# A change to a kernel

A Trainium2 kernel in raw Bass. Each change is traced through the code before it is run; then its result is given, and at the end why.

## The inputs

From the reference program:

~~~python
kernel_name = 'mk_gnn_preln_d2_gnn_r8_7b52c6'
~~~

The reference program's inputs, by name, type and shape:

~~~text
x: float32 [6250, 128]
src: int32 [100000]
dst: int32 [100000]
edge_attr_128: float32 [100000, 128]
L0_gnn_W1_nbr: float32 [128, 128]
L0_gnn_W1_root: float32 [128, 128]
L0_gnn_b1: float32 [128]
L0_gnn_W2_nbr: float32 [128, 128]
L0_gnn_W2_root: float32 [128, 128]
L0_gnn_b2: float32 [128]
L1_gnn_W: float32 [256, 384]
L1_gnn_b: float32 [256]
L1_gnn_gamma: float32 [256]
L1_gnn_beta: float32 [256]
~~~

## The kernel

This version passes the check below. Parts that the changes do not touch are left out, as marked.

~~~python
import concourse.bass as bass
from concourse import mybir
from contextlib import ExitStack
def build_gnn(nc, x, src_cols, dst_cols, src_rows, dst_rows, edge_t, w1n, w1r, w2n, w2r, b1, b2,
              wab, wc, lb, gamma_beta, out, edges):
    F32, BF16, I32, I16 = mybir.dt.float32, mybir.dt.bfloat16, mybir.dt.int32, mybir.dt.int16
    ALU = mybir.AluOpType
    ACT = mybir.ActivationFunctionType
    AX = mybir.AxisListType
    ds = bass.ds
    P = 128
    NP, F = x.shape
    NT = NP // P
    NB = 7
    NI = NT // NB
    GT = 4
    GE = GT * P
    NG = edge_t.shape[0]
    TILES = NG * GT
    E = edges
    FULL = -(-E // P)
    MISSED = 16 * (TILES - FULL)
    assert 0 <= MISSED < 16 * GT
    SL = 4
    ITER = NG // SL
    H2 = 2 * F
    MW = F + 4
    WT = 8
    JOBS = TILES // WT
# ... lines 30 to 41 left out
    MID = 15
    MIDS = FIRST // PER
# ... lines 44 to 73 stand in the diff
    SPLIT = 2 * len(PARTS)
    MOVED = [PAIRS + 2, PAIRS + 1]
# ... lines 76 to 79 left out
    Q_ORDER = [4, 5, 6, 0, 1, 2, 3]
    QB = 3
# ... lines 82 to 91 stand in the diff
    EARLY = NG - LATE
    assert FIRST % PER == 0 and PER % SD == 0 and MID * RZ >= SCAT + RZ and MID + MIDS < DITER
    assert SG == 2 * PAIRS * Z1 + ZN * ZG and ZN < NT
    HALF = NG // 2
    ctx = ExitStack()
    with ctx:
        def sb(name, shape, dt=F32):
            return ctx.enter_context(nc.sbuf_tensor(name, shape, dt))
        def dram(name, shape, dt=F32):
            return nc.dram_tensor(name, shape, dt).ap()
        def sem(name):
            return ctx.enter_context(nc.semaphore(name))
        h_tab = [dram("h0_tab", (NP, F)), dram("h1_tab", (NP, F))]
        p_tab = dram("p_tab", (NP, H2))
        z_tab = dram("z_tab", (NG, P, 2 * GE))
        m_tab = dram("m_tab", (SG * GE, MW))
        win_tab = dram("win_tab", (NG,), I32)
# ... lines 109 to 115 stand in the diff
        Q = sb("Q", [P, 3, NT, H2], BF16)
        stats = sb("stats", [P, 2, NG, 6])
        src_i = sb("src_i", [P, TILES], I32)
        src_f = sb("src_f", [P, TILES])
        dst_f = sb("dst_f", [P, TILES])
# ... lines 121 to 129 left out
        iota = sb("iota", [P, F])
# ... lines 131 to 134 left out
        wneg = sb("wneg", [P, NT])
# ... lines 136 to 138 left out
        words3 = sb("words3", [1, ITEMS], I32)
        rounds = sb("rounds", [1, 1], I32)
# ... lines 141 to 144 left out
        ARENA = 11776
        arena = sb("arena", [P, ARENA])
        q_space = Q[:].rearrange("p a b c -> p (a b c)").bitcast(F32)
        def carve(space, at, *shape, dt=F32):
            n = 1
            for d in shape:
                n *= d
            w = n if dt in (F32, I32) else n // 2
            assert at + w <= space.shape[1], (at, w)
            v = space[:, at:at + w]
            if dt != F32:
                v = v.bitcast(dt)
            if len(shape) == 2:
                v = v.rearrange("p (a b) -> p a b", a=shape[0])
            elif len(shape) == 3:
                v = v.rearrange("p (a b c) -> p a b c", a=shape[0], b=shape[1])
            return v, at + w
        AGG, _ = carve(arena, 0, NT, F + 1)
        ht_all, _ = carve(arena, 0, NT, F)
# ... lines 164 to 170 left out
        dr16, a = carve(q_space, a, 2, GE, dt=I16)
        dst_i, a = carve(q_space, a, TILES, dt=I32)
        gmn_i, a = carve(q_space, a, 2, dt=I32)
        gmx_i, a = carve(q_space, a, 2, dt=I32)
# ... lines 175 to 184 stand in the diff
        hs, a = carve(q_space, a, F)
        hst, a = carve(q_space, a, F)
# ... lines 187 to 201 left out
        o_s, a = carve(q_space, a, 2, NB * F)
        stats_flat = stats[:].rearrange("p a b c -> p (a b c)")
# ... lines 204 to 210 stand in the diff
        src_key, b = carve(q_space, b, DT)
        slot_dst, b = carve(q_space, b, ITEMS)
# ... lines 213 to 216 left out
        low_iota, b = carve(q_space, b, P, dt=I16)
        hot_iota_i, b = carve(q_space, a, HW, dt=I32)
        wide_dst, at_arena = carve(arena, at_arena, DT)
        slot_n, b = carve(q_space, b, 2 * GT, SPAN)
        tile_i, b = carve(q_space, b, 2, 2 * GT, dt=I32)
        tile_n, b = carve(q_space, b, 3, 2 * GT)
        span_row, at_arena = carve(arena, at_arena, DT + 1)
        word_lo, at_arena = carve(arena, at_arena, DG, dt=I32)
        word_hi, at_arena = carve(arena, at_arena, DG, dt=I32)
        assert at_arena <= ARENA - GT * MW
        item_lo, b = carve(q_space, b, ITEMS, dt=I32)
        item_hi, b = carve(q_space, b, ITEMS, dt=I32)
        x_space = X[:].rearrange("p a b -> p (a b)")
        prow_h, h = carve(H[:].rearrange("p a b -> p (a b)"), 0, SL * GT, H2)
        oht, _ = carve(H[:].rearrange("p a b -> p (a b)"), h, OD, GE, dt=BF16)
        h_parts = []
        for space, at, v0, v1 in ((x_space, 0, 0, 32), (stats_flat, TILES, 32, 40), (q_space, parts_o, 40, NT)):
            view, _ = carve(space, at, v1 - v0, HPW, dt=BF16)
# ... lines 235 to 239 left out
        def conv_row(s, k):
# ... lines 241 to 243 left out
        def item_sums(par):
            return A1 if par else A0
# ... lines 246 to 248 left out
        mrow_s, _ = carve(stats_flat, 0, 2, GT, MW)
# ... lines 250 to 254 left out
        outs, _ = carve(q_space, 0, NI, NB * F)
# ... lines 256 to 258 left out
        core_s, _ = carve(stats_flat, 2 * GT * MW, 2, GE)
        core = [core_h[:, q, :] for q in range(SL)] + [core_s[:, q, :] for q in range(2)] + [dst_f[:, 0:GE], WAB[:]]
        PS = ctx.enter_context(nc.psum_tensor("PS", [P, 8, 512], F32))
# ... lines 262 to 266 left out
        def bc(ap, n):
            return ap.unsqueeze(2).to_broadcast([ap.shape[0], ap.shape[1], n])
# ... lines 269 to 280 left out
        ln_sems.var, ln_sems.root, ln_sems.scaled = sem("ln_var"), sem("ln_root"), sem("ln_scaled")
        in_idx, in_x, in_w = sem("in_idx"), ring("in_x", (NI + 1) // 2), sem("in_w")
        iota_done, consts = sem("iota_done"), sem("consts")
        natural_ready = sem("natural_ready")
        natural_stored, words_in = sem("natural_stored"), sem("words_in")
        wait_done = sem("wait_done")
        tiles_ready, tiles_in = sem("tiles_ready"), sem("tiles_in")
# ... lines 288 to 294 left out
        rows_landed = ring("rows_landed", RP)
        dn = Sems()
        dn.part, dn.rest = ring("split_part", 3), ring("split_rest", 2)
        dn.hot_ready, dn.built, dn.evicted = sem("dense_hot_ready"), sem("dense_built"), sem("dense_evicted")
        dn.final, dn.acc_taken, dn.acc_half = sem("dense_final"), sem("dense_acc_taken"), sem("dense_acc_half")
        dn.acc_ready, dn.acc_summed = sem("dense_acc_ready"), sem("dense_acc_summed")
        dn.moved = ring("dense_counts_moved", 2)
        wide = Sems()
        wide.ready, wide.copied = sem("wide_ready"), sem("wide_copied")
        wide.landed, wide.used = sem("wide_landed"), sem("wide_used")
        group_done, product = sem("conv_group_done"), sem("node_product")
        root = Sems()
        root.staged = sem("root_staged")
        root.turned, root.lhs, root.product, root.done = (
            sem("root_turned"), sem("root_lhs"), sem("root_product"), sem("root_done"))
        conv, node = [], []
# ... lines 311 to 324 left out
        pq.turned, pq.evicted, pq.product = sem("pq_turned"), sem("pq_evicted"), sem("pq_product")
# ... lines 326 to 337 left out
        p1.done, p1.stats_done = sem("pass1_done"), sem("pass1_stats_done")
        p1.edges_landed, p1.z_stored = ring("pass1_edges_landed", SL), ring("pass1_z_stored", SL)
        norm = Sems()
        norm.var, norm.root = sem("norm_var"), sem("norm_root")
        norm.ready = sem("norm_ready")
# ... lines 343 to 349 left out
        sg.row_in, sg.hot_ready, sg.sums_zeroed = ring("sum_row_in", MR), sem("sum_hot_ready"), sem("sum_zeroed")
# ... lines 351 to 353 left out
        def stepper(eng, s, base=0):
            n = [0]
            def step(ins):
                n[0] += 1
                ins.then_inc(s, 1)
                eng.wait_ge(s, base + n[0])
            step.n = n
            return step
        def windows(eng, g, words=words):
# ... lines 363 to 409 left out
        def sorted_of(d, s):
# ... lines 411 to 414 left out
            elif isinstance(d, Mid):
                k = d.k
# ... lines 417 to 427 stand in the diff
                else:
                    with eng.Fori(b0, b1) as b:
                        for s in range(2 * CS):
                            slot(1, s, b)
                if b0 == 0:
                    extra()
            for s in range(END):
                slot(2, s, 0)
        def iteration(part, s, b):
            return (0, b * 2 + (1 + s // CS), CITER - 1)[part]
        def parity(part, s):
            return 0 if part != 1 else (s // CS + 1) % 2
# ... lines 440 to 449 stand in the diff
        def root_job(part, s, b):
# ... lines 451 to 458 stand in the diff
        def back(i, s, n):
# ... lines 460 to 481 left out
        def halves(c, n, first=False):
# ... lines 483 to 499 left out
        def _(sp):
# ... lines 501 to 509 left out
            def store_h(ready, k, tab):
                for i in range(NI):
                    sp.wait_ge(ready, i + 1)
                    sp.dma_start(rows_of(tab, i), H[:, i * NB:(i + 1) * NB, :]).then_inc(k.stored, 16)
            store_h(ln.source, ln, h_tab[0])
            sp.wait_ge(natural_ready, 2)
            sp.dma_start(dst16_tab.rearrange("(p c) e -> p c e", c=2), dr16[0:HALF]).then_inc(natural_stored, 16)
            sp.dma_start(win_tab.rearrange("(p c) -> p c", c=2), gw_i[0:HALF]).then_inc(natural_stored, 16)
            sp.wait_ge(natural_stored, 32)
            sp.dma_start(words[:], win_tab.rearrange("(a g) -> a g", a=1)).then_inc(words_in, 16)
# ... lines 520 to 544 stand in the diff
            for q in range(2):
                sp.wait_ge(dn.moved[q], 16 * MOVED[q])
            store_h(node[0].h_ready, node[0], h_tab[1])
# ... lines 548 to 640 left out
        def _(pool):
            nc.gpsimd.iota(iota_i[:], pattern=[[1, F]], base=0, channel_multiplier=0).then_inc(iota_done, 1)
# ... lines 643 to 649 stand in the diff
            pool.wait_ge(consts, 1)
# ... lines 651 to 653 left out
            def gather_all(table, row, freed, before, landed, first):
                depth = len(landed)
                for g in range(first, NG):
                    if table is not p_tab and g == MIDDLE:
                        pool.wait_ge(wide.ready, 1)
                        with pool.Fori(0, wide_rounds(pool)) as x:
                            pool.wait_ge(wide.used, tick(pool, wides))
                            nc.gpsimd.tensor_copy(wide_col, src_i[:, ds(x, 1)]).then_inc(wide.copied, 1)
                            pool.wait_ge(wide.copied, pool.snap(wides, min_val=1, max_val=2 * DT))
                            pool.sem_inc(wait_done, 1)
                            nc.gpsimd.indirect_dma_start(wide_row, None, table,
                                                         bass.IndirectOffsetOnAxis(wide_col, 0)
                                                         ).then_inc(wide.landed, 16)
                    s = (g - first) % depth
                    if table is p_tab and SL <= g < RP:
                        last = (g - SL + 1) * GT * H2 // F - 1
                        pool.wait_ge(pq.product, CP + len(SUBS) * (Q_ORDER.index(last // NB) + 1))
                    if g >= first + depth:
                        pool.wait_ge(freed, before + g - first - depth + 1)
                        pool.sem_inc(wait_done, 1)
                    for t in range(g * GT, min((g + 1) * GT, FULL)):
                        k = t - g * GT
                        nc.gpsimd.indirect_dma_start(row(s, k), None, table,
                                                     bass.IndirectOffsetOnAxis(src_i[:, t:t + 1], 0)
# ... lines 678 to 688 stand in the diff
            pool.wait_ge(p1.done, NG + SL)
# ... lines 690 to 694 left out
            pool.wait_ge(srt.pos_ready, JOBS + 1)
# ... lines 696 to 704 left out
        def _(act):
# ... lines 706 to 719 left out
            for c in range(2):
# ... lines 721 to 733 left out
                def first_part(p):
# ... lines 735 to 739 left out
                    nc.scalar.copy(part_of(v0, v1)[:, :, 0:F], H[:, v0:v1, :]).then_inc(dn.part[0], 1)
                def later_part(p, j):
                    v0, v1 = PARTS[p]
                    act.wait_ge(dn.rest[j - 1], p + DONE_P[c])
# ... lines 744 to 757 stand in the diff
                        ins = nc.scalar.copy(acc_deg[:, 0:1], PS[:, 4, 3 * F:3 * F + 1])
                    return ins
                def load_counts(m, par):
                    act.dma_start(item_sums(par).rearrange("p v t -> p (v t)"), square(count_tab, m)
# ... lines 762 to 777 stand in the diff
                        nc.scalar.copy(hist[0:NT, ds(js * WT, WT)], PS[0:NT, 6, 0:WT]).then_inc(srt.hist_taken, 1)
# ... lines 779 to 796 stand in the diff
                            first_part(p + 1)
                        later_part(p, 2)
                    if part > 0 and u == slots_of(part) - 2:
                        act.wait_ge(dn.final, m + (2 + c * ITEMS))
                        act.wait_ge(dn.acc_summed, m + c * ITEMS)
# ... lines 802 to 917 left out
        def _(dve):
# ... lines 919 to 971 left out
            v.scalar_tensor_tensor(gw_i[0:HALF], gmn_i[0:HALF], 64.0, gmx_i[0:HALF], ALU.mult, ALU.add
                                   ).then_inc(natural_ready, 1)
            tiles = dr_i[0:DP].rearrange("p c (t e) -> p (c t) e", e=P)
# ... lines 975 to 982 stand in the diff
            def add_sums(k, n, before):
# ... lines 984 to 988 left out
                v.tensor_tensor(a, a, pair_sums((n + 1) % k.banks, cols), ALU.add).then_inc(k.sum_added, 1)
# ... lines 990 to 1039 left out
            dve.wait_ge(natural_stored, 32)
            dve.wait_ge(words_in, 16)
            dve.wait_ge(floats_ready, 1)
            step(v.tensor_scalar(pos_i[:], src_i[:], 7, None, ALU.logical_shift_right))
            v.tensor_copy(src_win, pos_i[:]).then_inc(srt.win_ready, 1)
# ... lines 1045 to 1073 stand in the diff
                dve.sem_inc(k.sum_added, 1)
                pair = dve.alloc_register(f"dve_pair{c}")
                before = [dve.alloc_register(f"dve_before{c}_{j}") for j in range(k.banks - 1)]
# ... lines 1077 to 1080 left out
                    v.memset(PS[:, (j + 1) % k.banks, 0:F + 1], 0.0).then_inc(k.sum_ready, 1)
# ... lines 1082 to 1097 stand in the diff
                    if p >= 2:
                        dve.wait_ge(dn.part[2], p - 2 + DONE_P[c])
                    v.tensor_tensor(part_tmp[:, p % 2, 0:(v1 - v0) * F].rearrange("p (a b) -> p a b", b=F),
                                    H[:, v0:v1, :], part_of(v0, v1)[:, :, 0:F], ALU.subtract).then_inc(dn.rest[0], 1)
                def second_rest(p):
# ... lines 1103 to 1105 left out
                    tmp = part_tmp[:, p % 2, 0:(v1 - v0) * F].rearrange("p (a b) -> p a b", b=F)
                    v.tensor_tensor(tmp, tmp, part_of(v0, v1)[:, :, F:2 * F], ALU.subtract).then_inc(dn.rest[1], 1)
# ... lines 1108 to 1122 stand in the diff
                            first_rest(p + 1)
                    for x in ([0] if s == 0 else []) + [s + 1]:
                        js = sort_job(part, x, b)
                        if js is not None:
                            if c == 0 and not (isinstance(js, int) and js <= 1):
                                dve.wait_ge(srt.hist_ready, js - 1)
# ... lines 1129 to 1131 left out
                    js = sort_job(part, s, b)
                    if js is not None and c == 1:
                        place_by_rank(js, s % 2)
# ... lines 1135 to 1141 stand in the diff
                        v.tensor_tensor(acc_row, acc_row, PS[:, 4, 2 * F:3 * F], ALU.add).then_inc(dn.acc_ready, 1)
                    if part > 0 and u == slots_of(part) - 1:
                        it = m - 1
                        sum_by_window(k, it, words3, pair, before, slot_dst[:, ds(it, 1)], 1)
                def wide_tiles():
# ... lines 1147 to 1149 left out
                def add_root(jr):
                    dve.wait_ge(root.product, jr + (1 + NT))
# ... lines 1152 to 1329 left out
        def _(pe):
            mm, turn = nc.tensor.matmul, nc.tensor.transpose
# ... lines 1332 to 1337 left out
            for c in range(2):
# ... lines 1339 to 1350 left out
                if c == 1:
# ... lines 1352 to 1358 left out
                    mm(PS[0:KB, 5, 0:blocks * NT], upper[0:KB, 0:KB], hist_t[0:KB, :], start=True, stop=False,
                       skip_group_check=True)
                    for bt, (k0, k1) in enumerate(BATCH):
                        ins = mm(PS[0:KB, 5, k0 * NT:k1 * NT].rearrange("p (k w) -> p k w", w=NT),
                                 total_rep[0:NT, bt, :], rep(upper[0:NT, 0:NT], k1 - k0), start=False, stop=False,
                                 skip_group_check=True)
# ... lines 1365 to 1371 left out
                    mm(PS[0:1, 6, 0:SG], ones[0:NT, 0:1], passed[0:NT, :], start=True, stop=True
# ... lines 1373 to 1387 stand in the diff
                              part_of(v, v + 1)[:, :, 0:cols].rearrange("p a b -> p (a b)"), start=v == 0, stop=v == NT - 1)
# ... lines 1389 to 1402 left out
                def sum_acc(it):
# ... lines 1404 to 1406 left out
                    return mm(PS[:, 7, 0:1], ones_bf[:], ones_bf[:, 0:1], start=True, stop=True)
                def conv_slot(part, s, b):
                    m, u = iteration(part, s, b), s % CS
# ... lines 1410 to 1428 stand in the diff
                            if w == NT - 1:
                                ins.then_inc(dn.final, 1)
                    jr = root_job(part, s, b)
                    if jr is not None:
                        pe.wait_ge(root.done, jr + (1 + c * NT))
                        pe.wait_ge(root.staged, jr + (1 + c * NT))
                        turn(PS[:, 5, 0:F], hs, ident[:]).then_inc(root.turned, 1)
                    jr = root_job(part, s - 1, b)
                    if jr is not None:
                        pe.wait_ge(root.lhs, jr + (1 + c * NT))
# ... lines 1439 to 1441 left out
                    js = sort_job(part, s, b)
# ... lines 1443 to 1460 left out
                    mm(PS[:, 7, 0:1], ones_bf[:], ones_bf[:, 0:1], start=True, stop=True).then_inc(k.group_done, 1)
                    if part > 0 and u == n - 1:
                        pe.wait_ge(dn.acc_ready, m + c * ITEMS)
                        sum_acc(m - 1).then_inc(dn.acc_summed, 1)
                def wide_tiles():
                    with pe.Fori(0, wide_rounds(pe)) as x:
                        landed_now = pe.snap(tick(pe, wides) * 16)
                        lo, hi = windows(pe, pe.snap(x // GT, min_val=0, max_val=DG - 1))
                        pe.wait_ge(wide.landed, landed_now)
# ... lines 1470 to 1476 stand in the diff
                if c == 0:
                    pe.wait_ge(srt.hist_taken, JOBS + 1)
                else:
                    pe.wait_ge(srt.pos_ready, JOBS + 1)
                pe.wait_ge(root.done, NT + 1 + c * NT)
# ... lines 1482 to 1508 left out
            for c in range(CH):
# ... lines 1510 to 1514 left out
                ins.then_inc(pq.product, 1)
            pe.wait_ge(dn.part[2], SPLIT + CH)
            pe.sem_inc(p1.done, SL)
            pe.sem_inc(p1.oht_used, OD)
            pair = pe.alloc_register("pe_pair2")
            pe.reg_mov(pair, 0)
            def pass1(t, u):
# ... lines 1522 to 1529 stand in the diff
                        mm(PS[:, 2 * s + h, k * P:(k + 1) * P], p_row(u, k)[:, h * F:(h + 1) * F], ident[:],
                           is_transpose=True, start=k == 0, stop=False, skip_group_check=True)
                with pe.Fori(lo, hi) as w:
# ... lines 1533 to 1535 left out
                    for h in range(2):
                        for j in range(3):
                            part = Q[:, j, ds(w, 1), h * F:(h + 1) * F].rearrange("p a b -> p (a b)")
                            ins = mm(PS[:, 2 * s + h, :], part, hot, start=False, stop=False,
                                     skip_group_check=True)
                    ins.then_inc(p1.oht_used, 1)
                pe.wait_ge(p1.edges_landed[s], turn * 32 + 32)
                for h in range(2):
                    ins = mm(PS[:, 2 * s + h, :], WC[:, h * F:(h + 1) * F], ebuf[:, s, :], start=False, stop=True,
                             skip_group_check=True)
# ... lines 1546 to 1588 left out
def kernel(x, src, dst, edge_attr_128, L0_gnn_W1_nbr, L0_gnn_W1_root, L0_gnn_b1, L0_gnn_W2_nbr,
# ... lines 1590 to 1594 left out
    P, GE = 128, 512
    N, F = x.shape
    E = src.shape[0]
    NP = -(-N // P) * P
    NG = -(-E // GE)
# ... lines 1600 to 1605 left out
    sp, dp = padded(src, EP, N), padded(dst, EP, N)
# ... lines 1607 to 1626 left out
~~~

## The check

Each version is built for the chip and then run in the instruction-level simulator with its race detector on. The run must end, and the outputs must be finite and agree with the reference within bounds. A version can fail by a data race, a semaphore race, a deadlock, NaN or inf, wrong values, a read of memory that it has not written, or a refusal by the build. The simulator fills memory that was never written with NaN and refuses most reads of bytes that still belong to an earlier tile.

## Change 1, to the kernel above

~~~diff
--- before.py
+++ after.py
@@ -44,30 +44,30 @@
     OFF = [0, 3, 5, 8, 10, 13, 15, 18, PER]
     SD = 4
     EPS = 1e-5
-    SPAN = 8
-    IT = P // SPAN
-    ITEMS, FINE = 15, 4
-    UNITS = ITEMS * IT
-    FT = 2 * FINE * IT
-    DT = UNITS + FINE * IT
-    WIDE = DT // IT
-    HALF_SPAN = SPAN // 2
-    HH = NT * HALF_SPAN
+    SPECS = ([(2, 4, 32), (2, 6, 21), (2, 8, 16), (2, 8, 15)] + [(1, 6, 21)] * 2 + [(1, 7, 18)] * 3
+             + [(1, 8, 16)] * 2 + [(1, 9, 14)] * 4)
+    ORDER = [14, 0, 13, 1, 12, 2, 11, 3, 10, 9, 8, 7, 6, 5, 4]
+    FROM = [sum(n * units for n, _, units in SPECS[:i]) for i in range(len(SPECS) + 1)]
+    ITEM = [(FROM[i],) + SPECS[i] for i in ORDER]
+    ITEMS, DT, SPAN = len(ITEM), FROM[-1], 9
+    PAIRED = sum(n * units for n, _, units in SPECS if n == 2)
+    UNIT_AT = [sum(units for _, _, _, units in ITEM[:m]) for m in range(ITEMS + 1)]
+    TILE_AT = [sum(n * units for _, n, _, units in ITEM[:m]) for m in range(ITEMS + 1)]
     DG = DT // GT
     DP = DT // (2 * GT)
-    HW = NT * SPAN
-    HR = 8
-    CS, END = 8, 4
-    RP = 8
+    HW = (SPAN + 1) * NT
+    HOT = 448
+    HR = 10
+    CS, END = 7, 5
+    RP, CR = 8, 7
     OD, LATE = 8, 3
     CD = [2, 4]
     CITER = ITEMS + 1
     PAIRS = (CITER - 2) // 2
-    HALFWAY = FINE // 2
-    BUILT = {END: [0, 4, 8, 12, IT], CS: [0, 2, 4, 6, 8, 10, 12, 14, IT]}
-    FINAL = {END: [0, 17, 34, NT, NT], CS: [0, 7, 14, 21, 28, 35, 42, NT, NT]}
+    HALFWAY = 2
+    FINAL = {END: [0, 13, 26, 39, NT, NT], CS: [0, 8, 16, 24, 32, 41, NT, NT]}
     MID_SORTS, MID_ROOTS = 14, 7
-    SPLIT_AT = [0, 2, 4, 5, 6]
+    SPLIT_AT = [0, 2, 4, 5, 6, 6]
     PARTS = [(0, 8), (8, 16), (16, 24), (24, 32), (32, 40), (40, NT)]
     HPW = 3 * P + 2
     DONE_P = [1, 1 + len(PARTS)]
@@ -82,10 +82,11 @@
     LN_PARTS = [(0, 3), (3, 5), (5, 7)]
     ONE_BANK = QB + 1
     assert NI * NB == NT and ITER * SL == NG and NG % 4 == 0 and NT == ITER
-    USES = (NG - DG) // RP
+    USES = [len(range(r, NG - DG, CR)) for r in range(CR)] + [0] * (RP - CR)
+    LAST_ROW = (NG - DG - 1) % CR
     MIDDLE = DG + END + HALFWAY * 2 * CS
-    assert DG + 2 * END + 2 * PAIRS * CS == NG and CITER % 2 == 0 and IT % HR == 0
-    assert (NG - DG) % RP == 0 and 2 * CS % RP == 0 and FINE % 2 == 0 and FT % (2 * GT) == 0
+    assert DG + 2 * END + 2 * PAIRS * CS == NG and CITER % 2 == 0 and 2 * CS % CR == 0
+    assert PAIRED % (2 * GT) == 0 and DT % (2 * GT) == 0 and all(n * u * k <= n * P for n, u, k in SPECS)
     assert JOBS == PAIRS * MID_SORTS and NT == PAIRS * MID_ROOTS
     Z1, ZG, ZN = 8, 4, 45
     ZEROED = 2 * PAIRS + ZN
@@ -109,7 +110,7 @@
         base_tab = dram("base_tab", (TILES * NT,))
         dst16_tab = dram("dst16_tab", (NG, GE), I16)
         first_tab, span_tab = dram("first_tab", (DT,)), dram("span_tab", (DT,))
-        slot_tab = dram("slot_tab", (UNITS * SPAN,))
+        slot_tab, tile_slot_tab = dram("slot_tab", (ITEMS * P,)), dram("tile_slot_tab", (DT, SPAN))
         count_tab = dram("count_tab", (ITEMS, P, NT * P), BF16)
         X = sb("X", [P, NT, F])
         H = sb("H", [P, NT, F])
@@ -175,10 +176,9 @@
         gw_i, a = carve(q_space, a, 2, dt=I32)
         group_at_i, a = carve(q_space, a, NG, dt=I32)
         group_at, a = carve(q_space, a, NG)
-        tile_hot, h = carve(q_space, 0, HR, HW, dt=BF16)
+        tile_hot, h = carve(q_space, 0, HR, HOT, dt=BF16)
         hot_iota, h = carve(q_space, h, HW, dt=I16)
-        fine_iota, h = carve(q_space, h, HH, dt=I16)
-        rows, a = carve(q_space, a, RP * GT, F)
+        rows, a = carve(q_space, a, CR * GT, F)
         tile_stats, _ = carve(q_space, a, NT, 6)
         onehot, a = carve(q_space, a, max(CD), GE)
         xs, a = carve(q_space, a, F)
@@ -204,7 +204,7 @@
         src_win = stats_flat[:, 0:TILES]
         A0, b = carve(q_space, a, NT, P, dt=BF16)
         A1, at_arena = carve(arena, NT * (F + 1), NT, P, dt=BF16)
-        tile_low, at_arena = carve(arena, at_arena, HR, 2 * P, dt=BF16)
+        tile_low, at_arena = carve(arena, at_arena, HR, P, dt=BF16)
         part_tmp, _ = carve(arena, NT * (F + 1), 2, 9 * F)
         zeros, _ = carve(arena, ARENA - GT * MW, GT * MW)
         src_low, b = carve(q_space, b, DT)
@@ -417,11 +417,11 @@
             else:
                 return []
             return [(k, o) for o in range(OFF[s], OFF[s + 1])]
-        def in_conv(eng, slot, extra, written_out=False, first_out=False):
+        def in_conv(eng, slot, extra, written_out=False):
             for s in range(END):
                 slot(0, s, 0)
             for b0, b1 in ((0, HALFWAY), (HALFWAY, PAIRS)):
-                if written_out or (first_out and b0 == 0):
+                if written_out:
                     for b in range(b0, b1):
                         for s in range(2 * CS):
                             slot(1, s, b)
@@ -440,10 +440,11 @@
         def pool_group(part, s, b):
             return (DG + s, b * (2 * CS) + (DG + END + s), NG - END + s)[part]
         def row_slot(part, s):
-            return (s, END + s, NG - DG - END + s)[part] % RP
+            return (s, END + s, NG - DG - END + s)[part] % CR
         def landed(c, part, s, b):
-            n = (s // RP, b * (2 * CS // RP) + (END + s) // RP, (NG - DG - END + s) // RP)[part] + c * USES + 1
-            missed = c + ((part, s) == (2, END - 1)) if row_slot(part, s) == RP - 1 else 0
+            r = row_slot(part, s)
+            n = (s // CR, b * (2 * CS // CR) + (END + s) // CR, (NG - DG - END + s) // CR)[part] + (c * USES[r] + 1)
+            missed = c + ((part, s) == (2, END - 1)) if r == LAST_ROW else 0
             return n * (16 * GT) - missed * MISSED
         def sort_job(part, s, b):
             return b * MID_SORTS + s if part == 1 and 0 <= s < MID_SORTS else None
@@ -451,8 +452,16 @@
             return b * MID_ROOTS + s // 2 if part == 1 and 0 <= s < 2 * MID_ROOTS and s % 2 == 0 else None
         def slots_of(part):
             return CS if part == 1 else END
-        def tile_of(m, t):
-            return m * 2 * IT + 2 * t if m < FINE else FINE * IT + m * IT + t
+        def tiles_in_slot(m, u, n_slots):
+            n = TILE_AT[m + 1] - TILE_AT[m]
+            return range(n * u // n_slots, n * (u + 1) // n_slots)
+        def unit_of(m, t):
+            _, n, slots, _ = ITEM[m]
+            return t // n, t % n == 0, t % n == n - 1, slots
+        def previous_sort_job(part, s, b):
+            if part == 2:
+                return JOBS - 1 if s == 0 else None
+            return b * MID_SORTS + s - 1 if part == 1 and b * MID_SORTS + s > 0 else None
         def wide_rounds(eng):
             return eng.snap(nc.values_load(rounds[0:1, 0:1], engines=(eng.engine,), min_val=1, max_val=DT,
                                            skip_runtime_bounds_check_because="dst lie in the padded nodes"))
@@ -520,25 +529,28 @@
             sp.wait_ge(tiles_ready, 1)
             sp.dma_start(first_tab.rearrange("(p t) -> p t", t=2 * GT), tile_n[0:DP, 0, :]).then_inc(natural_stored, 16)
             sp.dma_start(span_tab.rearrange("(p t) -> p t", t=2 * GT), tile_n[0:DP, 2, :]).then_inc(natural_stored, 16)
-            fine_rows, fine_slots = FT // (2 * GT), FT * HALF_SPAN
-            sp.dma_start(slot_tab[0:fine_slots].rearrange("(p t k) -> p t k", t=2 * GT, k=HALF_SPAN),
-                         slot_n[0:fine_rows, :, HALF_SPAN:SPAN]).then_inc(natural_stored, 16)
-            sp.dma_start(slot_tab[fine_slots:UNITS * SPAN].rearrange("(p e) -> p e", e=2 * GT * SPAN),
-                         slot_n[fine_rows:DP].rearrange("p a b -> p (a b)")).then_inc(natural_stored, 16)
+            sp.dma_start(tile_slot_tab.rearrange("(p t) k -> p (t k)", t=2 * GT), slot_n[0:DP].rearrange("p t k -> p (t k)")
+                         ).then_inc(natural_stored, 16)
+            sp.dma_start(slot_tab.rearrange("(p m) -> p m", m=ITEMS), wneg[:, 1:ITEMS + 1]).then_inc(natural_stored, 16)
             sp.wait_ge(natural_stored, 96)
             sp.dma_start(wide_dst, first_tab.rearrange("(a t) -> a t", a=1).to_broadcast([P, DT])).then_inc(tiles_in, 16)
             sp.dma_start(span_row[0:1, 0:DT], span_tab.rearrange("(a t) -> a t", a=1)).then_inc(tiles_in, 16)
-            sp.dma_start(slot_dst, slot_tab.rearrange("(m p) -> p m", p=P), allow_slow_non_contiguous=True).then_inc(tiles_in, 16)
+            for m, (t0, n, slots, units) in enumerate(ITEM):
+                sp.dma_start(slot_tab[m * P:m * P + units * slots].rearrange("(u k) -> u k", k=slots),
+                             tile_slot_tab[t0:t0 + units * n, 0:slots].rearrange("(u n) k -> u n k", n=n)[:, 0, :]
+                             ).then_inc(natural_stored, 16)
+            sp.wait_ge(natural_stored, 96 + 16 * ITEMS)
+            sp.dma_start(slot_dst, slot_tab.rearrange("(m p) -> p m", p=P), allow_slow_non_contiguous=True).then_inc(natural_stored, 16)
             def zero_rows(g, n):
                 sp.dma_start(m_tab[ds(g * GE, n * GE), :].rearrange("(g p k) e -> p g (k e)", p=P, k=GT), rep(zeros, n)
                              ).then_inc(sg.rows_zeroed, 16)
             sp.wait_ge(agg_zeroed, 1)
             def store_counts(m, par, entry):
-                sp.wait_ge(dn.evicted, m * IT + (IT + 2))
+                sp.wait_ge(dn.evicted, UNIT_AT[m + 1] + 2)
                 sp.dma_start(square(count_tab, entry), item_sums(par).rearrange("p v t -> p (v t)")
                              ).then_inc(dn.moved[par], 16)
             store_counts(0, 0, 0)
-            with sp.Fori(0, PAIRS) as b:
+            for b in range(PAIRS):
                 for h in range(2):
                     store_counts(b * 2 + (1 + h), 1 - h, b * 2 + (1 + h))
                     zero_rows(b * (2 * Z1) + h * Z1, Z1)
@@ -643,7 +655,7 @@
             nc.gpsimd.iota(win_i[:, 0, :], pattern=[[-P, NT]], base=0, channel_multiplier=0).then_inc(iota_done, 1)
             nc.gpsimd.iota(win_i[:, 1, :], pattern=[[P, NT]], base=0, channel_multiplier=1).then_inc(iota_done, 1)
             nc.gpsimd.iota(group_at_i, pattern=[[GE, NG]], base=0, channel_multiplier=0).then_inc(iota_done, 1)
-            nc.gpsimd.iota(hot_iota_i, pattern=[[1, NT], [64, SPAN]], base=0, channel_multiplier=0).then_inc(iota_done, 1)
+            nc.gpsimd.iota(hot_iota_i, pattern=[[64, SPAN + 1], [1, NT]], base=0, channel_multiplier=0).then_inc(iota_done, 1)
             nc.gpsimd.memset(ones[:], 1.0)
             nc.gpsimd.memset(ones_bf[:], 1.0)
             nc.gpsimd.memset(zeros, 0.0)
@@ -678,11 +690,11 @@
                                                      ).then_inc(landed[s], 16)
             pool.wait_ge(in_idx, 48)
             pool.wait_ge(ln.stored, 16 * NI)
-            gather_all(h_tab[0], conv_row, conv[0].group_done, 0, rows_landed, DG)
+            gather_all(h_tab[0], conv_row, conv[0].group_done, 0, rows_landed[0:CR], DG)
             pool.wait_ge(node[0].h_ready, NI)
             nc.gpsimd.memset(AGG, 0.0).then_inc(agg_zeroed, 1)
             pool.wait_ge(node[0].stored, 16 * NI)
-            gather_all(h_tab[1], conv_row, conv[1].group_done, NG - DG, rows_landed, DG)
+            gather_all(h_tab[1], conv_row, conv[1].group_done, NG - DG, rows_landed[0:CR], DG)
             all_stored(pool, pq.p_stored)
             pool.wait_ge(p1.x_merged, NI)
             gather_all(p_tab, p_row, p1.done, SL, rows_landed, 0)
@@ -744,14 +756,10 @@
                     nc.scalar.copy(part_of(v0, v1)[:, :, j * F:(j + 1) * F],
                                    part_tmp[:, p % 2, 0:(v1 - v0) * F].rearrange("p (a b) -> p a b", b=F)
                                    ).then_inc(dn.part[j], 1)
-                def count_bank(t):
-                    return (2 if c == 0 else 6) + t % 2
-                def evict_tile(par, t):
-                    return nc.scalar.copy(item_sums(par).rearrange("p v (t k) -> p v t k", k=SPAN)[:, :, t, :],
-                                          PS[:, count_bank(t), 0:HW].rearrange("p (v k) -> p v k", k=SPAN))
-                def evict_pair(par, t):
-                    return nc.scalar.copy(item_sums(par).rearrange("p v (t h k) -> p t h v k", h=2, k=HALF_SPAN)[:, t],
-                                          PS[:, count_bank(t), 0:HW].rearrange("p (h v k) -> p h v k", h=2, v=NT))
+                def evict_unit(m, par, i):
+                    slots = ITEM[m][2]
+                    return nc.scalar.copy(item_sums(par)[:, :, i * slots:(i + 1) * slots],
+                                          PS[:, 2 + (UNIT_AT[m] + i) % 2, 0:slots * NT].rearrange("p (k v) -> p v k", v=NT))
                 def take_acc():
                     ins = nc.scalar.copy(acc_row, PS[:, 4, 0:F])
                     if c == 0:
@@ -762,16 +770,11 @@
                                   ).then_inc(dn.moved[par], 16)
                 def conv_slot(part, s, b):
                     m, u = iteration(part, s, b), s % CS
-                    jr, js = root_job(part, s - 2, b), sort_job(part, s - 1, b)
+                    js = previous_sort_job(part, s, b)
                     if (part, s, b) == (1, 0, 0):
                         act.wait_ge(dn.part[2], (c + 1) * len(PARTS))
                         if c == 1:
                             load_counts(1, 1)
-                    if jr is not None and c == 0:
-                        act.wait_ge(root.product, jr + 1)
-                        act.sem_inc(wait_done, 1)
-                        nc.scalar.copy(H[:, ds(jr, 1), :].rearrange("p a f -> p (a f)"), PS[:, 5, F:2 * F]
-                                       ).then_inc(root.done, 1)
                     if js is not None and c == 0:
                         act.wait_ge(srt.hist_ready, js + 1)
                         act.sem_inc(wait_done, 1)
@@ -779,18 +782,24 @@
                     jr = root_job(part, s, b)
                     if jr is not None:
                         nc.scalar.copy(hs, H[:, ds(jr, 1), :].rearrange("p a f -> p (a f)")).then_inc(root.staged, 1)
-                    built = BUILT[slots_of(part)]
-                    for t in range(built[u], built[u + 1]) if part < 2 and c == 0 else ():
-                        act.wait_ge(dn.built, m * IT + (t + 1 + HR))
-                        if t == 0:
+                    for t in tiles_in_slot(m, u, slots_of(part)) if part < 2 and c == 0 else ():
+                        i, _, last, _ = unit_of(m, t)
+                        if not last:
+                            continue
+                        act.wait_ge(dn.built, TILE_AT[m] + t + (1 + HR))
+                        if i == 0:
                             act.wait_ge(dn.final, m + 1)
                             if part == 1:
                                 act.wait_ge(dn.moved[parity(part, s)], b * 16 + 16 * (1 + s // CS))
-                        (evict_pair if m < FINE else evict_tile)(parity(part, s), t).then_inc(dn.evicted, 1)
+                        evict_unit(m, parity(part, s), i).then_inc(dn.evicted, 1)
                     jr = root_job(part, s, b)
                     if jr is not None:
                         act.wait_ge(root.turned, jr + (1 + c * NT))
                         nc.scalar.copy(hst, PS[:, 5, 0:F]).then_inc(root.lhs, 1)
+                    jr = root_job(part, s - 1, b)
+                    if jr is not None and c == 0:
+                        act.wait_ge(root.product, jr + 1)
+                        nc.scalar.copy(H[:, jr, :], PS[:, 5, F:2 * F]).then_inc(root.done, 1)
                     for p in range(SPLIT_AT[u], SPLIT_AT[u + 1]) if part == 0 else ():
                         later_part(p, 1)
                         if p + 1 < len(PARTS):
@@ -975,8 +984,10 @@
             step(v.tensor_reduce(tile_i[0:DP, 0, :], tiles, AX.X, ALU.min))
             step(v.tensor_reduce(tile_i[0:DP, 1, :], tiles, AX.X, ALU.max))
             step(v.tensor_copy(tile_n[0:DP, 0:2, :], tile_i[0:DP]))
-            fine = tile_n[0:FT // (2 * GT), 0, :]
-            step(v.tensor_scalar(fine, fine, -float(HALF_SPAN), None, ALU.add))
+            pairs = tile_n[0:PAIRED // (2 * GT), 0, :].rearrange("p (u n) -> p u n", n=2)
+            least = tile_n[0:PAIRED // (2 * GT), 2, 0:GT]
+            step(v.tensor_reduce(least, pairs, AX.X, ALU.min))
+            step(v.tensor_copy(pairs, bc(least, 2)))
             step(v.tensor_tensor(tile_n[0:DP, 2, :], tile_n[0:DP, 1, :], tile_n[0:DP, 0, :], ALU.subtract))
             v.tensor_tensor(slot_n[0:DP], bc(tile_n[0:DP, 0, :], SPAN), rep(iota[0:DP, 0:SPAN], 2 * GT), ALU.add
                             ).then_inc(tiles_ready, 1)
@@ -1045,29 +1056,32 @@
             dve.wait_ge(srt.win_ready, 1)
             step(v.tensor_copy(low_iota, iota_i[:]))
             step(v.tensor_copy(hot_iota, hot_iota_i))
-            step(v.tensor_copy(fine_iota.rearrange("p (v k) -> p v k", k=HALF_SPAN),
-                               hot_iota_i.rearrange("p (v k) -> p v k", k=SPAN)[:, :, HALF_SPAN:SPAN]))
             step(v.tensor_scalar(word_lo[0:1, :], words[0:1, 0:DG], 6, None, ALU.logical_shift_right))
             step(v.scalar_tensor_tensor(word_hi[0:1, :], word_lo[0:1, :], -64.0, words[0:1, 0:DG], ALU.mult, ALU.add))
-            for item, word, best in ((item_lo, word_lo, ALU.min), (item_hi, word_hi, ALU.max)):
-                fine_words = word[0:1, 0:FT // GT].rearrange("a (m g) -> a m g", m=FINE)
-                step(v.tensor_reduce(item[0:1, 0:FINE], fine_words, AX.X, best))
-                rest_words = word[0:1, FT // GT:DG].rearrange("a (m g) -> a m g", m=ITEMS - FINE)
-                step(v.tensor_reduce(item[0:1, FINE:ITEMS], rest_words, AX.X, best))
-            step(v.scalar_tensor_tensor(words3[0:1, :], item_lo[0:1, :], 64.0, item_hi[0:1, :], ALU.mult, ALU.add))
             step(v.scalar_tensor_tensor(src_low, src_win[:, 0:DT], -float(P), src_f[:, 0:DT], ALU.mult, ALU.add))
-            dve.wait_ge(tiles_in, 48)
+            dve.wait_ge(tiles_in, 32)
             step(v.tensor_tensor(src_key, dst_f[:, 0:DT], wide_dst, ALU.subtract))
-            step(v.tensor_scalar(wide_dst, src_key, float(SPAN), None, ALU.is_ge))
-            step(v.scalar_tensor_tensor(wide_dst, dst_f[:, 0:DT], 1.0, wide_dst, ALU.add, ALU.mult))
-            step(v.tensor_scalar(wide_dst, wide_dst, -1.0, None, ALU.add))
             step(v.scalar_tensor_tensor(src_key, src_key, 64.0, src_win[:, 0:DT], ALU.mult, ALU.add))
-            step(v.tensor_reduce(span_row[0:1, DT:DT + 1], span_row[0:1, 0:DT], AX.X, ALU.max))
-            step(v.tensor_copy(item_lo[0:1, 0:1], span_row[0:1, DT:DT + 1]))
-            step(v.tensor_scalar(item_hi[0:1, 0:1], item_lo[0:1, 0:1], 3, None, ALU.logical_shift_right))
-            step(v.tensor_scalar(item_hi[0:1, 0:1], item_hi[0:1, 0:1], 1.0, float(DT), ALU.min, ALU.mult))
-            v.tensor_scalar(rounds[:], item_hi[0:1, 0:1], 1.0, None, ALU.max).then_inc(wide.ready, 1)
-            dve.wait_ge(wide.ready, 1)
+            def item_tables():
+                for m, (t0, n, _, units) in enumerate(ITEM):
+                    groups = slice(t0 // GT, (t0 + n * units - 1) // GT + 1)
+                    v.tensor_reduce(item_lo[0:1, m:m + 1], word_lo[0:1, groups], AX.X, ALU.min)
+                    ins = v.tensor_reduce(item_hi[0:1, m:m + 1], word_hi[0:1, groups], AX.X, ALU.max)
+                step(ins)
+                step(v.scalar_tensor_tensor(words3[0:1, :], item_lo[0:1, :], 64.0, item_hi[0:1, :], ALU.mult, ALU.add))
+            def wide_tables():
+                step(v.tensor_tensor(wide_dst, dst_f[:, 0:DT], wide_dst, ALU.subtract))
+                for i, (_, slots, _) in enumerate(SPECS):
+                    t = slice(FROM[i], FROM[i + 1])
+                    v.tensor_scalar(span_row[0:1, t], span_row[0:1, t], float(slots), None, ALU.is_ge)
+                    ins = v.tensor_scalar(wide_dst[:, t], wide_dst[:, t], float(slots), None, ALU.is_ge)
+                step(ins)
+                step(v.scalar_tensor_tensor(wide_dst, dst_f[:, 0:DT], 1.0, wide_dst, ALU.add, ALU.mult))
+                step(v.tensor_scalar(wide_dst, wide_dst, -1.0, None, ALU.add))
+                step(v.tensor_reduce(span_row[0:1, DT:DT + 1], span_row[0:1, 0:DT], AX.X, ALU.max))
+                step(v.tensor_scalar(span_row[0:1, DT:DT + 1], span_row[0:1, DT:DT + 1], float(DT), 1.0, ALU.mult, ALU.max))
+                v.tensor_copy(rounds[:], span_row[0:1, DT:DT + 1]).then_inc(wide.ready, 1)
+                dve.wait_ge(wide.ready, 1)
             for c in range(2):
                 k, n = conv[c], node[c]
                 dve.wait_ge(agg_zeroed, c + 1)
@@ -1082,16 +1096,11 @@
                 if c == 1:
                     sort_tables()
                     dve.sem_inc(srt.pos_ready, 1)
-                def hot_pair(t, col):
-                    for h in range(2):
-                        v.tensor_scalar(tile_low[:, t % HR, h * P:(h + 1) * P], low_iota, src_low[:, col + h:col + h + 1],
-                                        None, ALU.is_equal)
-                        ins = v.tensor_scalar(tile_hot[:, t % HR, h * HH:(h + 1) * HH], fine_iota,
-                                              src_key[:, col + h:col + h + 1], None, ALU.is_equal)
-                    return ins
-                def hot_tile(t, col, key):
-                    v.tensor_scalar(tile_low[:, t % HR, 0:P], low_iota, src_low[:, ds(col, 1)], None, ALU.is_equal)
-                    return v.tensor_scalar(tile_hot[:, t % HR, :], hot_iota, key, None, ALU.is_equal)
+                def hot_tile(m, t):
+                    t0, n, slots, _ = ITEM[m]
+                    col, r, width = t0 + t, (TILE_AT[m] + t) % HR, (slots * NT + 1) // 2 * 2
+                    v.tensor_scalar(tile_low[:, r, :], low_iota, src_low[:, col:col + 1], None, ALU.is_equal)
+                    return v.tensor_scalar(tile_hot[:, r, 0:width], hot_iota[:, 0:width], src_key[:, col:col + 1], None, ALU.is_equal)
                 def first_rest(p):
                     v0, v1 = PARTS[p]
                     dve.wait_ge(dn.part[0], p + DONE_P[c])
@@ -1108,15 +1117,12 @@
                 def conv_slot(part, s, b):
                     m, u = iteration(part, s, b), s % CS
                     slots = (END, 2 * CS, 0)[part]
-                    built = BUILT[slots_of(part)]
                     for x in ([0] if s == 0 else []) + [s + 1]:
                         if x < slots and c == 0:
                             n = iteration(part, x, b)
-                            for t in range(built[x % CS], built[x % CS + 1]):
-                                d = tile_of(n, t)
-                                dve.wait_ge(dn.built, n * IT + t + 1)
-                                (hot_pair(t, d) if n < FINE else hot_tile(t, d, src_key[:, d:d + 1])
-                                 ).then_inc(dn.hot_ready, 1)
+                            for t in tiles_in_slot(n, x % CS, slots_of(part)):
+                                dve.wait_ge(dn.built, TILE_AT[n] + t + 1)
+                                hot_tile(n, t).then_inc(dn.hot_ready, 1)
                     for p in range(SPLIT_AT[u], SPLIT_AT[u + 1]) if part == 0 else ():
                         second_rest(p)
                         if p + 1 < len(PARTS):
@@ -1135,7 +1141,13 @@
                     jr = root_job(part, s - 1, b)
                     if jr is not None and c == 1:
                         add_root(jr)
+                    if c == 0 and (part, s, b) == (1, 0, 0):
+                        item_tables()
+                    if c == 0 and (part, s, b) == (1, 2, 0):
+                        wide_tables()
                     if part > 0 and u == slots_of(part) - 2:
+                        if c == 0 and m == 1:
+                            dve.wait_ge(natural_stored, 112 + 16 * ITEMS)
                         dve.wait_ge(dn.acc_taken, m + c * ITEMS)
                         v.tensor_tensor(acc_row, acc_row, PS[:, 4, F:2 * F], ALU.add).then_inc(dn.acc_half, 1)
                         dve.wait_ge(dn.acc_half, m + c * ITEMS)
@@ -1373,15 +1385,13 @@
                        ).then_inc(srt.base_summed, 1)
                     pe.wait_ge(node[0].h_ready, NI)
                     pe.wait_ge(srt.table_ready, 3)
-                def count_bank(t):
-                    return (2 if c == 0 else 6) + t % 2
-                def build(t):
-                    return mm(PS[:, count_bank(t), 0:HW], tile_low[:, t % HR, 0:P], tile_hot[:, t % HR, :], start=True, stop=True)
-                def build_pair(t):
-                    for h in range(2):
-                        ins = mm(PS[:, count_bank(t), h * HH:(h + 1) * HH], tile_low[:, t % HR, h * P:(h + 1) * P],
-                                 tile_hot[:, t % HR, h * HH:(h + 1) * HH], start=h == 0, stop=h == 1, skip_group_check=True)
-                    return ins
+                def build(m, t):
+                    i, first, last, slots = unit_of(m, t)
+                    r = (TILE_AT[m] + t) % HR
+                    if first:
+                        pe.wait_ge(dn.evicted, UNIT_AT[m] + i + 1)
+                    return mm(PS[:, 2 + (UNIT_AT[m] + i) % 2, 0:slots * NT], tile_low[:, r, :], tile_hot[:, r, 0:slots * NT],
+                              start=first, stop=last)
                 def final(par, v):
                     cols = 3 * F + (1 if c == 0 else 0)
                     return mm(PS[:, 4, 0:cols], item_sums(par)[:, v, :],
@@ -1410,19 +1420,18 @@
                     n = slots_of(part)
                     if (part, s) == (1, 0):
                         pe.wait_ge(dn.part[2], (c + 1) * len(PARTS))
-                    tiles = list(range(BUILT[n][u], BUILT[n][u + 1])) if part < 2 and c == 0 else []
+                    tiles = tiles_in_slot(m, u, n) if part < 2 and c == 0 else []
                     wins = list(range(FINAL[n][u], FINAL[n][u + 1])) if part > 0 else []
                     for x in range(max(len(tiles), 1)):
                         if tiles:
                             t = tiles[x]
-                            pe.wait_ge(dn.hot_ready, m * IT + (t + 1))
-                            pe.wait_ge(dn.evicted, m * IT + (t + 1))
-                            (build_pair if isinstance(m, int) and m < FINE else build)(t).then_inc(dn.built, 1)
+                            pe.wait_ge(dn.hot_ready, TILE_AT[m] + t + 1)
+                            build(m, t).then_inc(dn.built, 1)
                         share = max(len(tiles), 1)
                         for w in wins[len(wins) * x // share:len(wins) * (x + 1) // share]:
                             par = 1 - parity(part, s) if part == 1 else 0
                             if w == 0 and c == 0:
-                                pe.wait_ge(dn.evicted, m * IT + 2)
+                                pe.wait_ge(dn.evicted, UNIT_AT[m] + 2)
                             elif w == 0:
                                 pe.wait_ge(dn.moved[par], b * 16 + 16 * (MOVED[par] + 1) if part == 1 else 16 * (MOVED[0] + PAIRS + 1))
                             ins = final(par, w)
@@ -1470,7 +1479,7 @@
                         with pe.Fori(lo, hi):
                             sum_rows(lambda t: wide_row, 1, ones_bf[:, 0:1])
                         mm(PS[:, 7, 0:1], ones_bf[:], ones_bf[:, 0:1], start=True, stop=True).then_inc(wide.used, 1)
-                in_conv(pe, conv_slot, wide_tiles, first_out=c == 0)
+                in_conv(pe, conv_slot, wide_tiles, written_out=c == 0)
                 for j in range(k.banks - 1):
                     tick(pe, pair)
                 pe.wait_ge(k.sum_added, tick(pe, pair))
@@ -1522,8 +1531,8 @@
                 s, turn = u % SL, t * (RP // SL) + u // SL
                 g = t * RP + u
                 lo, hi = windows(pe, g)
-                missed = 2 * (u == RP - 1) + (isinstance(t, int) and g == NG - 1)
-                pe.wait_ge(rows_landed[u], t * (16 * GT) + (16 * GT * (2 * USES + 1) - missed * MISSED))
+                missed = 2 * (u == LAST_ROW) + (isinstance(t, int) and g == NG - 1)
+                pe.wait_ge(rows_landed[u], t * (16 * GT) + (16 * GT * (2 * USES[u] + 1) - missed * MISSED))
                 pe.wait_ge(p1.z_ready, g + 1)
                 for h in range(2):
                     for k in range(GT):
~~~

### Trace

1. Hunks in order.
- Constants: `SPECS`, `ORDER`, `ITEM`, new `DT`, `SPAN`=9, `HOT`, `HR`=10, `CS`=7, `END`=5, `CR`=7, `FINAL`, `SPLIT_AT`.
- `USES` becomes a list, with `LAST_ROW` and new asserts.
- DRAM: `slot_tab` now `(ITEMS * P,)`, `tile_slot_tab` added.
- Carves: `tile_hot`, `hot_iota`, `rows`, `tile_low`; `fine_iota` removed.
- `in_conv` loses `first_out`; `landed` and `row_slot` go modulo `CR`; helpers `tiles_in_slot`, `unit_of`, `previous_sort_job` added.
- SP: stores to `tile_slot_tab`, a `wneg` fill of `slot_tab`, 15 DRAM copies, a `slot_dst` load; the `store_counts` loop unrolled.
- Pool: `hot_iota_i` order; `rows_landed[0:CR]`.
- ACT: `evict_unit` (banks 2 and 3, `A0`/`A1`), the root copy moved further down the slot body and one slot earlier.
- DVE: pair minima; `item_tables` and `wide_tables` moved inside the loop; `hot_tile`.
- PE: `build` accumulates in banks 2 and 3; `final` waits; pass-1 landed counts.

2. Constants. `FROM` runs 0, 64, 106, 138, 168, 189, 210, 228, 246, 264, 280, 296, 310, 324, 338, 352, so `DT`=352 and `DG`=88. `ITEMS`=15 gives `CITER`=16 and `PAIRS`=7. The old values (DG 76, END 4, CS 8) gave 76+8+112=196=NG. The new ones give 88+10+98=196. `PAIRED`=168 is a multiple of 8, 352 is a multiple of 8, and JOBS=98=7*14. The asserts hold.

3. Do the landed counts still add up? NG-DG=108 groups over 7 slots gives `USES` of 16 for r=0..2 and 15 for r=3..6. `LAST_ROW`=107%7=2... 7*15=105, so 107%7=2, and the uses are [16,16,16,15,15,15,15]. In part 2, s=4 the row is (103+5)... the index is 108-5+4=107, row 2, n=15+1=16, with the missed tiles subtracted there. A loop trip advances 14 groups, two per row, and `2 * CS // CR`=2. Row 7 has zero uses, and pass 1 waits 512/8-style counts with `USES[7]`=0. This closes.

4. PE `build`. For m=0 (ORDER 14: n=1, slots 9, 14 units) the output is 9*49=441 fp32 columns, inside one 2 KiB bank. The first eviction wait is UNIT_AT+i+1 = 1 for i=0 and 2 for i=1, and `sp.wait_ge(dn.evicted, UNIT_AT[m + 1] + 2)` implies a start credit of two, so bank i%2 is free when it is waited on. For paired tiles the first has start and the second stop, alone in the bank. ACT waits `TILE_AT[m] + t + (1 + HR)`, matching a credit of HR used by `TILE_AT[n] + t + 1` on DVE. The ring depth agrees: tile t reuses slot t%10 once tile t-10 is built. The width of 442 is within 448.

5. The root copy. ACT now writes `H[:, jr, :]` after `root.product` from the slot before; PE's next `root.done` wait is unchanged. `jr` must be an int, which the old `m < FINE` on ACT already needed. This closes for c==0.

6. SP tables. The fill of `slot_tab` and the `tile_slot_tab` store raise `natural_stored` from 32 to 96 along with first and span: four stores, 32+64=96. Then 15 copies end at 336, waited in full before `slot_dst` is loaded, which ends at 352=112+240. DVE waits `112 + 16 * ITEMS`=352 before the first `sum_by_window` on `slot_dst`. Closed.

7. Does every column of an item's counts get written? `evict_unit` writes `item_sums(par)[:, :, i * slots:(i + 1) * slots]`. Item m=0 uses parity 0, `A0`, with 14*9=126 columns. The old evictions wrote 16*8=128. Columns 126 and 127 of `A0` get no eviction for m=0, 2, 4 or 6; m=8 (8*16) is the first to fill them. Yet `final` reads `item_sums(par)[:, v, :]`, all 128, and `store_counts(0, 0, 0)` stores the whole buffer. `slot_dst` is negative there, but a zero one-hot does not cancel a NaN. Whether an earlier phase wrote those words is in omitted lines, so this stays a serious possibility. `A1` begins with m=1 (4*32=128), fully written.

8. Where do `item_lo` and `item_hi` live? `A0, b = carve(q_space, a, NT, P, dt=BF16)` takes 3136 words at `a`. Later `hot_iota_i, b = carve(q_space, a, HW, dt=I32)` restarts at `a`, and `slot_n`, `tile_i`, `tile_n`, `item_lo`, `item_hi` follow on that `b`. The offsets are 490, +72, +16, +24 = 602, so `item_lo` is at words a+602..616 and `item_hi` at a+617..631. These are inside `A0`: word 602 is bf16 element 1204, that is v=9, column 52, on partition 0.

9. Could an omitted line between the two carves move `a`? Setting it to the running `b` would place `hot_iota_i` on `low_iota`, which DVE copies first and keeps using. The overlay on `A0` is the reading the printed lines support: scratch used before the counts begin.

10. Is the scratch still used only before the counts? The removed lines computed `item_lo` and `item_hi` before the loop. Now `if c == 0 and (part, s, b) == (1, 0, 0): item_tables()` writes them in slot (1, 0, 0). By then ACT has evicted item 0 into `A0` during part 0. PE in iteration m=1 runs `final(0, v)` over v=0..48: `FINAL[7]` gives v 0..7 in slot 0 and 8..15 in slot 1, so v=9 is read in slot 1. SP's `store_counts(0, 0, 0)` also reads `A0`, any time after `dn.evicted` reaches 16.

11. Does anything order DVE's write against those reads? `item_tables` contains only its own `step` waits. DVE's other waits nearby are `dn.built`, `srt.hist_ready`, and `k.sum_ready` and `k.sum_added` in `sum_by_window`: none follows the count-0 store's completion on `dn.moved[0]` or the completion of `final` for v=9. PE's waits before `final` are `dn.evicted` and `dn.hot_ready`; DVE's `hot_ready` for slot 1 is incremented before `item_tables` is issued, so it does not cover it. The engines are independent and synchronise only through semaphores, as the Trainium skill's big-picture page states. The write and both reads are unordered. The stored and multiplied counts for partition 0, window 9 would also be replaced by integer bit patterns.

12. `wide_tables` writes `wide_dst` and `span_row`, in the arena, and `rounds`; these do not touch `A0`. The pool reads `wide.ready` at MIDDLE, well after slot 2. This ends without a fault.

13. Weighing: the scratch overlay in slot (1, 0, 0) collides on every schedule with the DMA store and the PE read of `A0`, and a race detector should report it. The unwritten columns 126 and 127 are a rival, dependent on omitted earlier use of the same words. The forecast is a data race.

Verdict before the run: it fails with a data race (chance of passing: 10 in 100).

### Result

The version read memory that it had not written, or went out of bounds.

~~~text
RuntimeError: Attempt to read data for sbuf tensor Q (id: 8) accessed memory that's partially uninitialized
~~~

## Trying a fix

Step 7 found this fault: `A0` lies in `Q`, and item 0 evicts 14 * 9 = 126 of 128 columns, so `store_counts` and `final` meet unwritten words. Zeroing the rest cures it. Steps 8 to 11 name another likely fault: `item_lo` and `item_hi` overwrite live `A0`; they need their own arena words.

~~~diff
--- before.py
+++ after.py
@@ -224,7 +224,7 @@
         word_lo, at_arena = carve(arena, at_arena, DG, dt=I32)
         word_hi, at_arena = carve(arena, at_arena, DG, dt=I32)
+        item_lo, at_arena = carve(arena, at_arena, ITEMS, dt=I32)
+        item_hi, at_arena = carve(arena, at_arena, ITEMS, dt=I32)
         assert at_arena <= ARENA - GT * MW
-        item_lo, b = carve(q_space, b, ITEMS, dt=I32)
-        item_hi, b = carve(q_space, b, ITEMS, dt=I32)
         x_space = X[:].rearrange("p a b -> p (a b)")
         prow_h, h = carve(H[:].rearrange("p a b -> p (a b)"), 0, SL * GT, H2)
@@ -1061,4 +1061,5 @@
             step(v.scalar_tensor_tensor(src_low, src_win[:, 0:DT], -float(P), src_f[:, 0:DT], ALU.mult, ALU.add))
             dve.wait_ge(tiles_in, 32)
+            step(v.memset(A0[:, :, ITEM[0][2] * ITEM[0][3]:P], 0.0))
             step(v.tensor_tensor(src_key, dst_f[:, 0:DT], wide_dst, ALU.subtract))
             step(v.scalar_tensor_tensor(src_key, src_key, 64.0, src_win[:, 0:DT], ALU.mult, ALU.add))
~~~

The zeros are written after `tiles_in` reaches 32, when the overlaid scratch is dead, and before any `hot_ready`, which orders PE, ACT and SP behind them. Later short items leave finite counts in the tail, against negative `slot_dst`. The printed arena carves end at word 10978, so 30 more stay below 11248. The risks are an arena user or an earlier access to `A0` in left-out lines, and another fault hidden behind the first read. Chance of passing: 76 in 100.

The patched version passed the check.

The run confirms that the two edits together pass the check; the patched version was not run on a chip. The zeros cure the unwritten tail of `A0`. Moving `item_lo` and `item_hi` to `arena` was not tested alone, so the overlay fault rests on the code. The deferred `item_tables` stays. The price is one more memset with its wait on DVE before the loop, and 30 arena words.

## Why change 1 failed

The rule comes from the check and the message: a full-width read such as the matmul's in `final` or the DMA's in `store_counts` needs every word written first. Before the change, 16*8=128 columns per item wrote all of `A0` before `final` and `store_counts` read it. The overlaid scratch does not stand in for that: it leaves most of the tail words untouched.

The overlay has its own rule: scratch that shares a buffer's words must be finished with before the buffer is filled, or be written only after the buffer's last reader. The earlier kernel computed both item rows before the loop.

On a chip, stale finite bytes would reach only accumulator rows 126 and 127, which the apparently negative `slot_dst` drops; a NaN or inf pattern would survive multiplication by zero. Harm depends on leftover bytes; not run.

The trace in hindsight. Step 7 found the real fault, then called it dependent on omitted lines, and step 13 ranked it below the race. The quote "a rival, dependent on omitted earlier use of the same words" was left untested. Step 8's own offsets (490, 72, 16, 24, then 30 more) end at word 632, while `A0` has 3136; from v=10 on, that printed scratch covers nothing. At v=7 the tail word, 511, lies in `slot_n`, which the printed code writes only on `0:DP`, 44 partitions, and `FINAL[CS]` puts v=7 in slot 0, ahead of v=9 in slot 1. Step 7's caution about omitted lines was sound: only the message shows that none of them had filled the whole tail. Step 13's "collides on every schedule" claims too much: a missing order makes a race, not a collision in every run.

Steps 8 to 11 describe a second fault that the arithmetic supports. No run shows it, since this run stopped at the uninitialized read and the patched version mends both at once.

Step 3's "512/8-style counts" is meaningless: with `USES[7]`=0 the first pass-1 wait on that row is 64.

To carry over. When a change makes a producer fill fewer columns than a full-width reader or DMA takes, multiply out the width written for the first use of each buffer, and check what wrote the remainder.
